# A change to a kernel

A Trainium2 kernel in raw Bass. Each change is traced through the code before it is run; then its result is given, and at the end why.

## The inputs

From the reference program:

~~~python
kernel_name = 'mk_gnn_preln_d4_gnn_r32_aa1ee0'
~~~

The reference program's inputs, by name, type and shape:

~~~text
x: float32 [625, 512]
src: int32 [10000]
dst: int32 [10000]
edge_attr_128: float32 [10000, 128]
edge_attr_4: float32 [10000, 4]
edge_attr_8: float32 [10000, 8]
edge_attr_8_n2: float32 [10000, 8]
edge_type_8: int32 [10000]
edge_weight: float32 [10000]
L0_gnn_Wqkv: float32 [512, 1536]
L0_gnn_bqkv: float32 [1536]
L0_gnn_Wo: float32 [512, 512]
L0_gnn_bo: float32 [512]
L0_gnn_ln1_g: float32 [512]
L0_gnn_ln1_b: float32 [512]
L0_gnn_W1: float32 [512, 2048]
L0_gnn_b1: float32 [2048]
L0_gnn_W2: float32 [2048, 512]
L0_gnn_b2: float32 [512]
L0_gnn_ln2_g: float32 [512]
L0_gnn_ln2_b: float32 [512]
L1_gnn_W_up0: float32 [128, 128]
L1_gnn_W_up1: float32 [128, 128]
L1_gnn_W_mlp1: float32 [8, 64]
L1_gnn_W_mlp2: float32 [64, 64]
L1_gnn_W_mlp3: float32 [64, 64]
L1_gnn_W_mlp4: float32 [64, 512]
L1_gnn_W_out0: float32 [256, 128]
L1_gnn_W_out1: float32 [256, 128]
L2_gnn_hk_W1: float32 [640, 512]
L2_gnn_hk_b1: float32 [512]
L2_gnn_hk_g: float32 [512]
L2_gnn_hk_be: float32 [512]
L2_gnn_hk_W2: float32 [512, 512]
L2_gnn_hk_b2: float32 [512]
L2_gnn_hv_W1: float32 [640, 512]
L2_gnn_hv_b1: float32 [512]
L2_gnn_hv_g: float32 [512]
L2_gnn_hv_be: float32 [512]
L2_gnn_hv_W2: float32 [512, 512]
L2_gnn_hv_b2: float32 [512]
L2_gnn_hq_W1: float32 [512, 512]
L2_gnn_hq_b1: float32 [512]
L2_gnn_hq_g: float32 [512]
L2_gnn_hq_be: float32 [512]
L2_gnn_hq_W2: float32 [512, 512]
L2_gnn_hq_b2: float32 [512]
L2_gnn_no_W1: float32 [1024, 512]
L2_gnn_no_b1: float32 [512]
L2_gnn_no_g: float32 [512]
L2_gnn_no_be: float32 [512]
L2_gnn_no_W2: float32 [512, 512]
L2_gnn_no_b2: float32 [512]
L3_gnn_W: float32 [512, 512]
L3_gnn_a_src: float32 [8, 64]
L3_gnn_a_dst: float32 [8, 64]
L3_gnn_et_emb: float32 [8, 8]
L3_gnn_ln_gamma: float32 [512]
L3_gnn_ln_beta: float32 [512]
~~~

## The kernel

This version passes the check below. Parts that the changes do not touch are left out, as marked.

~~~python
import math
from contextlib import ExitStack
import concourse.bass as bass
from concourse import mybir
F32 = mybir.dt.float32
I32 = mybir.dt.int32
BF16 = mybir.dt.bfloat16
ALU = mybir.AluOpType
ACT = mybir.ActivationFunctionType
AX = mybir.AxisListType
P = 128
NODES, D = 625, 512
NB = 5
EDGES = 10000
EP, EC = 125, 80
NT = EDGES // P + 1 + NB
# ... lines 17 to 22 stand in the diff
RW = RS + 128
F_SRC, F_DST, F_W, F_TYPE, F_A4, F_A8, F_A8N = 0, 1, 2, 3, 4, 8, 16
SEG = SLOTS // P
# ... lines 26 to 28 left out
class Env:
    pass
def hold(eng, *waits):
    waits = [(sem, value) for sem, value in waits if not (isinstance(value, int) and value <= 0)]
    for sem, value in waits:
        eng.wait_ge(sem, value)
    if waits:
        eng.nop(nofuse=True)
def turns(eng, n, body):
# ... lines 38 to 43 stand in the diff
    def __call__(self, ins):
        ins.then_inc(self.sem, 1)
        self.n += 1
    def settle(self):
        hold(self.eng, (self.sem, self.base + self.n))
# ... lines 49 to 61 left out
def ln_scalar(a, e, s, src, dst, func):
# ... lines 63 to 65 left out
    for b in range(NB):
        a.activation(dst[:, b, :], src[:, b, :], func, bias=e.nbias[:, b:b + 1],
                     scale=e.rstd[:, b:b + 1]).then_inc(s.normed, 1)
def ln_sems(e, name):
    s = Env()
    s.stats, s.aggr, s.vare, s.sd = e.sem(f"{name}_stats"), e.sem(f"{name}_aggr"), e.sem(f"{name}_vare"), e.sem(f"{name}_sd")
    s.rstd, s.norm, s.normed = e.sem(f"{name}_rstd"), e.sem(f"{name}_norm"), e.sem(f"{name}_normed")
# ... lines 73 to 77 left out
        def _(v):
            ln_vector(v, e, s, src)
        @block.scalar
        def _(a):
            ln_scalar(a, e, s, src, dst, func)
def node_linear(e, name, srcs, dstT, gb, funcT, lin, evac, ln=None):
    nc = e.nc
    s = ln_sems(e, name) if ln else None
    turned, copied = e.sem(f"{name}_turned"), e.sem(f"{name}_copied")
    summed, taken = e.sem(f"{name}_summed"), e.sem(f"{name}_taken")
# ... lines 88 to 90 left out
    R = 4
# ... lines 92 to 151 left out
    done = e.sem(f"{name}_stored")
    with e.nc.Block() as block:
        @block.sync
        def _(sp):
            for table, tile in pairs:
                sp.dma_start(table.rearrange("(b p) n -> p b n", p=P), tile).then_inc(done, 16)
            sp.wait_ge(done, 16 * len(pairs))
# ... lines 159 to 207 left out
            for tile, src in ((e.srcs, i["src"]), (e.dsts, i["dst"]), (e.kinds, i["edge_type_8"]), (e.weights, i["edge_weight"])):
# ... lines 209 to 217 left out
    fields = e.sem("fields")
    marked, used, cleared = e.sem("cnt_marked"), e.sem("cnt_used"), e.sem("cnt_cleared")
# ... lines 220 to 228 left out
            def turn(it):
                for u in range(U):
                    hold(v, (used, it * U + (u + 1)))
                    v.tensor_scalar(e.mark[:, u, :], e.nodeno[0:EP, :], e.dstf[:, bass.ds(it * U + u, 1)], None,
                                    ALU.is_equal).then_inc(marked, 1)
# ... lines 234 to 307 left out
    cols, gone = e.sem("rec_cols"), e.sem("rec_gone")
# ... lines 309 to 311 left out
            def turn(it):
                for u in range(U):
                    hold(a, (written[u], it * 16))
                    a.activation(e.recbuf[:, u, 0:RS], e.small[:, bass.ds(it * U + u, 1), :].rearrange("p a f -> p (a f)"), ACT.Copy).then_inc(staged, 1)
                    a.activation(e.recbuf[:, u, RS:RW], e.a128[:, bass.ds(it * U + u, 1), :].rearrange("p a f -> p (a f)"), ACT.Copy).then_inc(staged, 1)
# ... lines 317 to 336 left out
        def _(pe):
            pe.transpose(e.ps[0][0:NT, 0:P], e.dloc[:, :], e.ident[:, :]).then_inc(sv, 1)
# ... lines 339 to 418 left out
def segment_softmax(e, name, H, floor_zero):
    nc = e.nc
    io, sv = e.sem(f"{name}_io"), e.sem(f"{name}_steps")
    turned, ex = e.sem(f"{name}_turned"), e.sem(f"{name}_exp")
    W = H * SEG
# ... lines 424 to 430 left out
    with nc.Block() as block:
# ... lines 432 to 481 left out
        def _(a):
            a.wait_ge(ex, 1)
            a.activation(A, A, ACT.Exp).then_inc(ex, 1)
        @block.sync
        def _(sp):
            sp.dma_start(A3, e.rowd[0:H, 0:SLOTS].rearrange("h (p j) -> p h j", p=P)).then_inc(io, 16)
# ... lines 488 to 513 stand in the diff
        i = pe.transpose(ps[0:H, u * P:(u + 1) * P], lg[:, u, 0:H], e.ident[:, :])
    i.then_inc(turned, 1)
def split3(v, st, e, dst, src, width):
# ... lines 517 to 525 left out
def split_table(e, name, dst, src, width):
    with e.nc.Block() as block:
        @block.vector
        def _(v):
            split3(v, Steps(v, e.sem(f"{name}_split")), e, dst, src, width)
def at_destination(pe, e, ps, t, table, a, b):
    blk = pe.value_load(e.blki[0:1, bass.ds(t, 1)], min_val=0, max_val=NB - 1)
    for k in range(3):
        i = pe.matmul(ps, e.ohT[:, bass.ds(t * P, P)], table[:, bass.ds(blk, 1), k, a:b].rearrange("p a n -> p (a n)"),
# ... lines 535 to 576 stand in the diff
            def turn(it):
                hold(a, (turned, it + 1), (stored, it * 16))
                a.activation(e.rowb[0:H, :], e.ps[0][0:H, :], ACT.Copy).then_inc(rows, 1)
            turns(a, NI, turn)
        @block.sync
        def _(sp):
            def turn(it):
                hold(sp, (rows, it + 1))
                sp.dma_start(e.rowd[0:H, bass.ds(it * (U * P), U * P)], e.rowb[0:H, :]).then_inc(stored, 16)
            turns(sp, NI, turn)
            sp.wait_ge(stored, 16 * NI)
# ... lines 588 to 609 stand in the diff
                hold(a, (turned, it))
                a.dma_start(e.rowb[0:H, :], e.rowd2[0:H, bass.ds(it * (U * P), U * P)]).then_inc(rowin, 16)
                hold(a, (turned, it + 1))
                a.activation(e.wt[:, bass.ds(it * U, U), 0:H], e.ps[7][:, 0:U * H].rearrange("p (u h) -> p u h", u=U),
                             ACT.Copy).then_inc(wts, 1)
# ... lines 615 to 637 stand in the diff
                    i = pe.transpose(e.ps[7][:, u * H:(u + 1) * H], e.rowb[0:H, u * P:(u + 1) * P], e.ident[0:H, 0:H])
                i.then_inc(turned, 1)
            def sums(it):
                for u in range(U):
                    blk = pe.value_load(e.blki[0:1, bass.ds(it * U + u, 1)], min_val=0, max_val=NB - 1)
                    hold(pe, (oh, it * U + (u + 1)), (msg, it * U + (u + 1)))
                    pe.matmul(e.ps[6][:, bass.ds(blk * 16, H)], e.oh[:, u, :],
# ... lines 645 to 651 stand in the diff
            weights(0)
            turns(pe, NI - 1, turn)
            sums(NI - 1)
def divide_sums(e, name, H, guard, bias=None):
# ... lines 656 to 679 left out
def ffn(e):
    nc = e.nc
    M = 4 * D // P
    up, gel, down, got = e.sem("f_up"), e.sem("f_gelu"), e.sem("f_down"), e.sem("f_got")
    parts = ((0, 512), (512, NB * P))
    R = 3
# ... lines 686 to 730 left out
def l1_table(e):
    nc = e.nc
    turned, copied, summed, taken = (e.sem(f"u_{f}") for f in ("turned", "copied", "summed", "taken"))
    scale = 1.0 / math.sqrt(P) * SILU_2MOM / math.sqrt(64.0)
    with nc.Block() as block:
        @block.tensor
        def _(pe):
            for b in range(NB):
                if b >= 2:
                    pe.wait_ge(copied, b - 1)
                for c in range(4):
                    src = e.h[:, b, 0:P] if c == 0 else e.h[:, b, P:D].rearrange("p (u m) -> p m u", m=3)[:, c - 1, :]
# ... lines 743 to 753 left out
        def _(a):
            for b in range(NB):
                a.wait_ge(turned, b + 1)
                a.activation(e.hT[:, 0:4, b * P:(b + 1) * P], e.ps[b % 2].rearrange("p (c n) -> p c n", c=4),
                             ACT.Copy).then_inc(copied, 1)
        @block.vector
        def _(v):
            for b in range(NB):
                v.wait_ge(summed, b + 1)
                v.tensor_scalar(e.t0[:, b, :], e.ps[2 + b % 2][:, :], scale, None, ALU.mult).then_inc(taken, 1)
# ... lines 764 to 889 stand in the diff
        @block.vector
        def _(v):
            for b in range(NB):
                v.tensor_copy(dst[:, b, :], e.acc[:, b * D:(b + 1) * D]).then_inc(taken, 1)
            v.wait_ge(taken, NB)
def l1_out(e, first, second):
    nc = e.nc
    turned, copied, summed, taken = (e.sem(f"o_{f}") for f in ("turned", "copied", "summed", "taken"))
    scale = 1.0 / math.sqrt(2.0 * P) / 10.0
    with nc.Block() as block:
# ... lines 900 to 927 left out
        def _(v):
            for b in range(NB):
                v.wait_ge(summed, b + 1)
                ps = e.ps[2 + b % 2]
                v.scalar_tensor_tensor(out=e.x[:, b, 0:P], in0=ps[:, 0:P], scalar=scale, in1=e.x[:, b, 0:P],
                                       op0=ALU.mult, op1=ALU.add).then_inc(taken, 1)
                xv = e.x[:, b, P:D].rearrange("p (n m) -> p m n", m=3)
                v.scalar_tensor_tensor(out=xv, in0=ps[:, P:D].rearrange("p (m n) -> p m n", m=3), scalar=scale, in1=xv,
                                       op0=ALU.mult, op1=ALU.add).then_inc(taken, 1)
def l2_edges(e):
# ... lines 938 to 954 stand in the diff
            self.r = off % 2
    def steps_loop(eng, head, body, tail):
        head()
        def turn(it):
            for u in range(U):
                body(T(it, u + 2), T(it, u + 1), T(it, u), T(it, u + 3))
# ... lines 961 to 963 left out
        tail(T(0, NT - 1), T(0, NT - 2))
    with nc.Block() as block:
        @block.gpsimd
# ... lines 967 to 973 stand in the diff
                for u in range(U):
                    hold(sp, (vo, it * U + (u + 1)))
                    sp.dma_start(e.vd[bass.ds((it * U + u) * P, P), :], e.vout[:, u, :]).then_inc(vst[u], 16)
                    hold(sp, (rc, it * U + (u + 1)))
                    sp.dma_start(e.rowd[0:H, bass.ds((it * U + u) * P, P)], e.rowb[0:H, u * P:(u + 1) * P]).then_inc(rst[u], 16)
# ... lines 979 to 983 left out
        def _(pe):
# ... lines 985 to 987 left out
            def first(t):
# ... lines 989 to 997 left out
            def second(t):
# ... lines 999 to 1006 left out
            def row(t):
# ... lines 1008 to 1071 left out
        def _(v):
            def norms(t):
                at = t.n * LN
# ... lines 1075 to 1096 left out
            def product(t):
                at = t.n * (PR + 1)
                hold(v, (m2k, t.n + 1), (got[1][t.u], t.turn * 16 + 16), (rt, t.turn * U))
                v.tensor_tensor(e.prod[:, :], e.ps[5][:, :], e.qg[:, t.u, 0:D], ALU.mult).then_inc(lgr, 1)
                hold(v, (lgr, at + 1))
# ... lines 1102 to 1110 stand in the diff
                product(T(0, 0))
            def body(t1, t0, tb, t2):
                norms(t1)
                product(t0)
            def tail(t0, tb):
                product(t0)
            steps_loop(v, head, body, tail)
# ... lines 1118 to 1153 stand in the diff
                hold(a, (turned, it + 1), (stored, it * 16))
                a.activation(e.rowb[0:H, :], e.ps[0][0:H, :], ACT.Copy).then_inc(rows, 1)
            turns(a, NI, turn)
        @block.sync
        def _(sp):
            def turn(it):
                hold(sp, (rows, it + 1))
                sp.dma_start(e.rowd[0:H, bass.ds(it * (U * P), U * P)], e.rowb[0:H, :]).then_inc(stored, 16)
            turns(sp, NI, turn)
            sp.wait_ge(stored, 16 * NI)
def load(e, name, pairs, later=()):
    done = e.sem(f"{name}_loaded")
# ... lines 1166 to 1173 left out
def rows(w):
# ... lines 1175 to 1181 left out
def program(nc, i, out):
    ctx = ExitStack()
    e = Env()
    e.nc = nc
    with ctx:
        uses = {}
        def sb(name, shape, dt=F32, scope=ctx):
            uses[name] = uses.get(name, 0) + 1
            t = scope.enter_context(nc.sbuf_tensor(f"{name}_{uses[name]}", shape, dt))
            return t
        sems = Env()
        sems.scope, sems.held = ctx.enter_context(ExitStack()), []
        def sem(name):
            handle = sems.scope.enter_context(nc.semaphore(name))
# ... lines 1196 to 1203 stand in the diff
        e.landed = landed
        def renew():
            with nc.Block() as block:
                @block.gpsimd
                def _(g):
                    for handle in sems.held:
                        g.sem_clear(handle)
            sems.scope.close()
            sems.held.clear()
        def table(name, n, w):
# ... lines 1214 to 1216 left out
        e.h3d = table("h3d", 64, SLOTS)
# ... lines 1218 to 1220 left out
        e.vd = table("vd", SLOTS, D)
        e.tq = table("tq", NN, D)
        e.tv = table("tv", NN, D)
        e.ts = table("ts", NN, D)
        e.th = table("th", NN, D)
        e.tkv = table("tkv", NN, 2 * D)
        e.tq2 = table("tq2", NN, D + 16)
        e.tes = table("tes", NN, 8)
        e.dlocd = table("dlocd", NT, P)
        e.psum = ctx.enter_context(nc.psum_tensor("psum", [P, 8 * 512], F32))
        e.ps = [e.psum[:, k * 512:(k + 1) * 512] for k in range(8)]
        e.acc = e.psum[:, 0:ACC]
# ... lines 1233 to 1238 left out
        e.zeros = sb("zeros", [P, 512])
        e.lane = sb("lane", [P, P])
        e.srcI = sb("srcI", [P, NT], I32)
        e.dstI = sb("dstI", [P, NT], I32)
        e.blki = sb("blki", [P, NT], I32)
        e.dloc = sb("dloc", [P, NT])
# ... lines 1245 to 1248 left out
        e.srt = sb("srt", [P, NT, RS])
# ... lines 1250 to 1255 left out
        e.vare = sb("vare", [P, NB])
        e.sd = sb("sd", [P, NB])
# ... lines 1258 to 1262 left out
        e.lg = sb("lg", [P, U, 16])
        e.oh = sb("oh", [P, U, P])
# ... lines 1265 to 1290 left out
            e.base = sb("base", [P, NB * P], F32, sc)
# ... lines 1292 to 1297 left out
            e.blk = sb("blk", [P, NT], F32, sc)
# ... lines 1299 to 1317 left out
                def _(v):
                    v.tensor_copy(e.lowerb[:, :], e.lower[:, :]).then_inc(lowb, 1)
                    v.wait_ge(lowb, 1)
# ... lines 1321 to 1336 left out
            e.tk3 = sb("tk3", [P, NB, 3, D], BF16, s1)
# ... lines 1338 to 1382 left out
        with ExitStack() as sc:
# ... lines 1384 to 1386 left out
            e.Wm1 = sb("Wm1", [8, 64], F32, sc)
            e.Wm2 = sb("Wm2", [64, 64], F32, sc)
            e.Wm3 = sb("Wm3", [64, 64], F32, sc)
            e.Wm4 = sb("Wm4", [64, 512], F32, sc)
            e.Wo0 = sb("Wo0", [P, 2, P], F32, sc)
            e.Wo1 = sb("Wo1", [P, 2, P], F32, sc)
            e.fin = sb("fin", [P, U, 8], F32, sc)
            e.fT = sb("fT", [8, 512], F32, sc)
            e.hh1 = sb("hh1", [64, 512], F32, sc)
            e.hh2 = sb("hh2", [64, 512], F32, sc)
# ... lines 1397 to 1403 stand in the diff
                           (e.Wo0[:, :, :], rows(i["L1_gnn_W_out0"])), (e.Wo1[:, :, :], rows(i["L1_gnn_W_out1"]))])
            node_ln(e, "n1", e.x, e.h, ACT.Relu)
# ... lines 1406 to 1414 stand in the diff
        with ExitStack() as sc:
            e.hvb2 = sb("hvb2", [P, D], F32, sc)
# ... lines 1417 to 1473 left out
                    e.gkv = sb("gkv", [P, U, 2 * D], F32, s3)
                    e.qg = sb("qg", [P, U, D + 16], F32, s3)
# ... lines 1476 to 1507 left out
                    def _(v):
                        for b in range(NB):
                            v.tensor_tensor(e.x[:, b, :], e.x[:, b, :], e.h[:, b, :], ALU.add).then_inc(xh, 1)
                        v.wait_ge(xh, NB)
# ... lines 1512 to 1515 left out
        with ExitStack() as sc:
# ... lines 1517 to 1523 left out
            e.tes_ = sb("tes_", [P, NB, 8], F32, sc)
            e.ted_ = sb("ted_", [P, NB, 8], F32, sc)
# ... lines 1526 to 1533 stand in the diff
                           (e.asrc[:, :], spread(i["L3_gnn_a_src"].rearrange("h d -> (h d)"))),
                           (e.adst[:, :], spread(i["L3_gnn_a_dst"].rearrange("h d -> (h d)"))),
# ... lines 1536 to 1540 left out
                def _(pe):
                    for c in range(4):
                        for r in range(4):
                            k = pe.transpose(e.ps[c][:, r * P:(r + 1) * P], e.W3[:, r, c * P:(c + 1) * P], e.ident[:, :])
                        k.then_inc(wt_, 1)
                @block.vector
                def _(v):
                    for c in range(4):
                        v.wait_ge(wt_, c + 1)
                        v.tensor_copy(e.W3T[:, c, :], e.ps[c][:, :]).then_inc(wc_, 1)
# ... lines 1551 to 1570 left out
            fin = e.sem("fin")
            with nc.Block() as block:
                @block.vector
                def _(v):
                    for b in range(NB):
                        v.tensor_tensor(e.t0[:, b, :], e.t0[:, b, :], e.h[:, b, :], ALU.add).then_inc(fin, 1)
                    v.wait_ge(fin, NB)
            node_ln(e, "n4", e.t0, e.t1, ACT.Identity)
            stored = e.sem("stored")
            with nc.Block() as block:
# ... lines 1581 to 1591 left out
                def _(sp):
                    sp.wait_ge(fin, 4 * NB)
                    sp.dma_start(out[0:(NB - 1) * P, :].rearrange("(b p) n -> p b n", p=P), e.x[:, 0:NB - 1, :]).then_inc(stored, 16)
# ... lines 1595 to 1601 stand in the diff
        e.segA = sb("segA", [P, 16 * SEG], F32, scope)
        e.segF = sb("segF", [P, 16 * SEG], F32, scope)
# ... lines 1604 to 1619 left out
~~~

## The check

Each version is built for the chip and then run in the instruction-level simulator with its race detector on. The run must end, and the outputs must be finite and agree with the reference within bounds. A version can fail by a data race, a semaphore race, a deadlock, NaN or inf, wrong values, a read of memory that it has not written, or a refusal by the build. The simulator fills memory that was never written with NaN and refuses most reads of bytes that still belong to an earlier tile.

## Change 1, to the kernel above

~~~diff
--- before.py
+++ after.py
@@ -17,6 +17,8 @@
 U = 4
 NI = NT // U
 IS = 6
+RING = 2 * IS
+RT = RING // U
 SLOTS = NT * P
 PAD_NODE = NODES
 RS = 24
@@ -38,6 +40,12 @@
     body(0)
     with eng.Fori(1, n) as it:
         body(it)
+def ring_turns(eng, body):
+    for r in range(RT):
+        body(r, r, 0)
+    with eng.Fori(1, NI // RT) as big:
+        for r in range(RT):
+            body(big * RT + r, r, big)
 class Steps:
     def __init__(self, eng, sem, base=0):
         self.eng, self.sem, self.base, self.n = eng, sem, base, 0
@@ -488,26 +496,32 @@
             sp.wait_ge(ex, 2)
             sp.dma_start(e.rowd2[0:H, 0:SLOTS].rearrange("h (p j) -> p h j", p=P), A3).then_inc(io, 16)
             sp.wait_ge(io, 32)
-def gather_loop(g, e, name, fetches, free, got, extra=None):
+def gather_loop(g, e, name, fetches, free, got, extra=None, ring=RING, K=1):
     cols = e.sem(f"{name}_cols")
-    K, S = len(fetches), IS
+    F, S = len(fetches), IS
     def turn(it):
         for half in range(2):
             first = it * (2 * S) + half * S
             for k, (index, table, buf) in enumerate(fetches):
                 g.tensor_copy(e.idx[:, k, half, :], index[:, bass.ds(first, S)]).then_inc(cols, 1)
-            hold(g, (cols, it * (2 * K) + (half + 1) * K))
+            hold(g, (cols, it * (2 * F) + (half + 1) * F))
             for j in range(S):
-                u = (half * S + j) % U
-                hold(g, (free, first + (j + 1)))
+                u = (half * S + j) % ring
+                hold(g, (free, first * K + (j + 1 - ring) * K))
                 for k, (index, table, buf) in enumerate(fetches):
                     g.indirect_dma_start(buf[:, u, :], None, table[:, :],
                                          bass.IndirectOffsetOnAxis(ap=e.idx[:, k, half, j:j + 1], axis=0)).then_inc(got[k][u], 16)
                 if extra:
                     extra(g, first + j, u)
     turns(g, NT // (2 * S), turn)
-def gather_sems(e, name, n):
-    return [e.landed() for k in range(n)]
+class RingRows:
+    def __init__(self, e):
+        self.sems, self.base = e.ring_landed, e.ring_base.count
+        e.ring_base.count += 16 * (NT // RING)
+    def of_turn(self, r, big):
+        return [self.of_tile(r * U + u, big) for u in range(U)]
+    def of_tile(self, slot, big):
+        return (self.sems[slot], big * 16 + (self.base + 16))
 def row_transposes(pe, e, it, lg, H, lg_ready, ps, row_free, turned):
     hold(pe, (lg_ready, it + 1), (row_free, it))
     for u in range(U):
@@ -535,42 +549,46 @@
                       start=(k == 0), stop=(k == 2))
     return i
 def logits_l0(e):
-    H = 8
+    H, BANKS = 8, 6
     nc = e.nc
-    got = gather_sems(e, "a0", 1)
-    free, turned, rows, keys = e.sem("a0_free"), e.sem("a0_turned"), e.sem("a0_rows"), e.sem("a0_keys")
-    stored = e.sem("a0_stored")
+    got = RingRows(e)
+    turned, rows, keys, stored = e.sem("a0_turned"), e.sem("a0_rows"), e.sem("a0_keys"), e.sem("a0_stored")
     ready, summed, multiplied = e.sem("a0_ready"), e.sem("a0_summed"), e.sem("a0_multiplied")
+    def bank(r, u):
+        return e.ps[1 + (r * U + u) % BANKS]
     with nc.Block() as block:
         @block.gpsimd
         def _(g):
-            gather_loop(g, e, "a0", [(e.srcI, e.tq, e.gb0)], free, got)
-        @block.vector
-        def _(v):
-            v.sem_inc(free, U)
-            def turn(it):
+            gather_loop(g, e, "a0", [(e.srcI, e.tq, e.gb0)], multiplied, [got.sems])
+        @block.vector
+        def _(v):
+            def turn(it, r, big):
                 for u in range(U):
-                    hold(v, (got[0][u], it * 16 + 16), (keys, it * U + (u + 1)), (summed, it))
-                    v.tensor_tensor(e.gb2[:, u, :], e.gb0[:, u, :], e.ps[1 + u][:, :], ALU.mult).then_inc(multiplied, 1)
-                    hold(v, (multiplied, it * U + (u + 1)))
-                    v.sem_inc(free, 1)
-                hold(v, (turned, it))
+                    hold(v, got.of_tile(r * U + u, big), (keys, it * U + (u + 1)), *([(summed, it)] if u == 0 else []))
+                    v.tensor_tensor(e.gb2[:, u, :], e.gb0[:, r * U + u, :], bank(r, u)[:, :], ALU.mult).then_inc(multiplied, 1)
+                hold(v, (multiplied, it * U + U), (turned, it))
                 v.tensor_reduce(e.lg[:, :, 0:H], e.gb2[:, :, :].rearrange("p u (h d) -> p u h d", h=H), AX.X,
                                 ALU.add).then_inc(summed, 1)
                 hold(v, (summed, it + 1))
                 v.tensor_tensor(e.lg[:, :, 0:H], e.lg[:, :, 0:H], e.asum[:, bass.ds(it * U, U), :], ALU.add).then_inc(ready, 1)
-            turns(v, NI, turn)
+            ring_turns(v, turn)
         @block.tensor
         def _(pe):
-            def keys_of(it):
+            def keys_of(it, r):
                 for u in range(U):
-                    hold(pe, (multiplied, it * U - (U - 1 - u)))
-                    at_destination(pe, e, e.ps[1 + u][:, :], it * U + u, e.tk3, 0, D).then_inc(keys, 1)
-            def turn(it):
-                keys_of(it + 1)
+                    hold(pe, (multiplied, it * U + (u + 1 - BANKS)))
+                    at_destination(pe, e, bank(r, u)[:, :], it * U + u, e.tk3, 0, D).then_inc(keys, 1)
+            def turn(it, r):
+                keys_of(it + 1, (r + 1) % RT)
                 row_transposes(pe, e, it, e.lg, H, ready, e.ps[0], rows, turned)
-            keys_of(0)
-            turns(pe, NI - 1, turn)
+            keys_of(0, 0)
+            for r in range(RT):
+                turn(r, r)
+            with pe.Fori(1, NI // RT - 1) as big:
+                for r in range(RT):
+                    turn(big * RT + r, r)
+            for r in range(RT - 1):
+                turn(NI - RT + r, r)
             row_transposes(pe, e, NI - 1, e.lg, H, ready, e.ps[0], rows, turned)
         @block.scalar
         def _(a):
@@ -588,22 +606,22 @@
 def weighted_sums(e, name, H, table):
     DH = D // H
     nc = e.nc
-    got = gather_sems(e, name, 1) if table is not None else [[e.sem(f"{name}_got{u}") for u in range(U)]]
-    free, rowin, wts = e.sem(f"{name}_free"), e.sem(f"{name}_rowin"), e.sem(f"{name}_weights")
+    got = RingRows(e) if table is not None else [e.sem(f"{name}_got{r}") for r in range(RT)]
+    used, rowin, wts = e.sem(f"{name}_used"), e.sem(f"{name}_rowin"), e.sem(f"{name}_weights")
     turned, oh, msg = e.sem(f"{name}_turned"), e.sem(f"{name}_marks"), e.sem(f"{name}_msgs")
     with nc.Block() as block:
         if table is not None:
             @block.gpsimd
             def _(g):
-                gather_loop(g, e, name, [(e.srcI, table, e.gb0)], free, got)
+                gather_loop(g, e, name, [(e.srcI, table, e.gb0)], msg, [got.sems])
         else:
             @block.sync
             def _(sp):
-                def turn(it):
-                    for u in range(U):
-                        hold(sp, (free, it * U + (u + 1)))
-                        sp.dma_start(e.gb0[:, u, :], e.vd[bass.ds((it * U + u) * P, P), :]).then_inc(got[0][u], 16)
-                turns(sp, NI, turn)
+                def turn(it, r, big):
+                    hold(sp, (msg, (it - RT + 1) * U))
+                    sp.dma_start(e.gb0[:, r * U:(r + 1) * U, :],
+                                 e.vd[bass.ds(it * (U * P), U * P), :].rearrange("(u p) n -> p u n", p=P)).then_inc(got[r], 16)
+                ring_turns(sp, turn)
         @block.scalar
         def _(a):
             def turn(it):
@@ -615,23 +633,22 @@
             turns(a, NI, turn)
         @block.vector
         def _(v):
-            def turn(it):
-                hold(v, (wts, it + 1))
+            def turn(it, r, big):
+                hold(v, (wts, it + 1), *([(got[r], big * 16 + 16)] if table is None else []))
                 for u in range(U):
-                    hold(v, (got[0][u], it * 16 + 16), (free, it * U + (u + 1)))
+                    hold(v, *([got.of_tile(r * U + u, big)] if table is not None else []), (used, it * U + (u + 1 - U)))
                     v.tensor_scalar(e.oh[:, u, :], e.lane[:, :], e.dloc[:, bass.ds(it * U + u, 1)], None,
                                     ALU.is_equal).then_inc(oh, 1)
                     v.tensor_tensor(e.gb2[:, u, :].rearrange("p (h d) -> p h d", h=H),
-                                    e.gb0[:, u, :].rearrange("p (h d) -> p h d", h=H),
+                                    e.gb0[:, r * U + u, :].rearrange("p (h d) -> p h d", h=H),
                                     e.wt[:, bass.ds(it * U + u, 1), 0:H].rearrange("p a h -> p h a").to_broadcast([P, H, DH]),
                                     ALU.mult).then_inc(msg, 1)
-            turns(v, NI, turn)
+            ring_turns(v, turn)
         @block.tensor
         def _(pe):
             for b in range(NB):
                 pe.matmul(e.acc[:, b * D:(b + 1) * D], e.zeros[:, 0:P], e.zeros[:, :], start=True, stop=True)
             pe.matmul(e.ps[6][:, :], e.zeros[:, 0:P], e.zeros[:, :], start=True, stop=True)
-            pe.sem_inc(free, U)
             def weights(it):
                 hold(pe, (rowin, it * 16 + 16), (wts, it))
                 for u in range(U):
@@ -645,7 +662,7 @@
                               e.wt[:, bass.ds(it * U + u, 1), 0:H].rearrange("p a h -> p (a h)"), start=False, stop=True,
                               skip_group_check=True)
                     pe.matmul(e.acc[:, bass.ds(blk * D, D)], e.oh[:, u, :], e.gb2[:, u, :], start=False, stop=True,
-                              skip_group_check=True).then_inc(free, 1)
+                              skip_group_check=True).then_inc(used, 1)
             def turn(it):
                 weights(it + 1)
                 sums(it)
@@ -764,126 +781,203 @@
 SILU_2MOM = 1.679177
 def l1_mlp(e):
     nc = e.nc
-    stored = e.sem("m_stored")
-    sems = {f: e.sem(f"m_{f}") for f in ("fin", "ft", "ftc", "mm1", "a1", "mm2", "a2", "mm3", "a3")}
+    stored, fin, ft, ftc, mm1, a1, mm2, a2, mm3, a3 = (
+        e.sem(f"m_{f}") for f in ("stored", "fields", "turned", "copied", "mm1", "a1", "mm2", "a2", "mm3", "a3"))
+    def steps(eng, stages):
+        top = max(lead for lead, stage in stages)
+        def step(s, all_of_them=False):
+            for lead, stage in stages:
+                if all_of_them or 0 <= s + lead < NI:
+                    stage(s + lead)
+        for s in range(-top, 1):
+            step(s)
+        with eng.Fori(1, NI - top) as s:
+            step(s, True)
+        for s in range(NI - top, NI):
+            step(s)
     with nc.Block() as block:
         @block.scalar
         def _(a):
-            def turn(it):
-                hold(a, (sems["ft"], it))
-                a.activation(e.fin[:, :, :], e.srt[:, bass.ds(it * U, U), F_A8:F_A8 + 8], ACT.Copy).then_inc(sems["fin"], 1)
-                hold(a, (sems["ft"], it + 1), (sems["mm1"], it))
-                a.activation(e.fT[0:8, :], e.ps[0][0:8, :], ACT.Copy).then_inc(sems["ftc"], 1)
-                hold(a, (sems["mm1"], it + 1), (sems["mm2"], it))
-                a.activation(e.hh1[0:64, :], e.ps[1][0:64, :], ACT.Silu, scale=1.0 / math.sqrt(8.0)).then_inc(sems["a1"], 1)
-                hold(a, (sems["mm2"], it + 1), (sems["mm3"], it))
-                a.activation(e.hh2[0:64, :], e.ps[2][0:64, :], ACT.Silu, scale=SILU_2MOM / 8.0).then_inc(sems["a2"], 1)
-                hold(a, (sems["mm3"], it + 1), (stored, it * 16))
-                a.activation(e.h3[0:64, :], e.ps[3][0:64, :], ACT.Silu, scale=SILU_2MOM / 8.0).then_inc(sems["a3"], 1)
-            turns(a, NI, turn)
+            def fields(t):
+                hold(a, (ft, t))
+                a.activation(e.fin[:, :, :], e.srt[:, bass.ds(t * U, U), F_A8:F_A8 + 8], ACT.Copy).then_inc(fin, 1)
+            def turned(t):
+                hold(a, (ft, t + 1), (mm1, t))
+                a.activation(e.fT[0:8, :], e.ps[0][0:8, :], ACT.Copy).then_inc(ftc, 1)
+            def silu(t, done, used, ps, dst, by, signal):
+                hold(a, (done, t + 1), used)
+                a.activation(dst[0:64, :], ps[0:64, :], ACT.Silu, scale=by).then_inc(signal, 1)
+            steps(a, [(0, lambda t: silu(t, mm3, (stored, t * 16), e.ps[3], e.h3, SILU_2MOM / 8.0, a3)),
+                      (1, lambda t: silu(t, mm2, (mm3, t), e.ps[2], e.hh2, SILU_2MOM / 8.0, a2)),
+                      (2, lambda t: silu(t, mm1, (mm2, t), e.ps[1], e.hh1, 1.0 / math.sqrt(8.0), a1)),
+                      (3, turned), (4, fields)])
         @block.sync
         def _(sp):
             def turn(it):
-                hold(sp, (sems["a3"], it + 1))
+                hold(sp, (a3, it + 1))
                 sp.dma_start(e.h3d[:, bass.ds(it * (U * P), U * P)], e.h3[0:64, :]).then_inc(stored, 16)
             turns(sp, NI, turn)
             sp.wait_ge(stored, 16 * NI)
         @block.tensor
         def _(pe):
-            def turn(it):
-                hold(pe, (sems["fin"], it + 1), (sems["ftc"], it))
+            def turn_fields(t):
+                hold(pe, (fin, t + 1), (ftc, t))
                 for u in range(U):
                     i = pe.transpose(e.ps[0][0:8, u * P:(u + 1) * P], e.fin[:, u, :], e.ident[:, :])
-                i.then_inc(sems["ft"], 1)
-                hold(pe, (sems["ftc"], it + 1), (sems["a1"], it))
-                pe.matmul(e.ps[1][0:64, :], e.Wm1[0:8, :], e.fT[0:8, :], start=True, stop=True).then_inc(sems["mm1"], 1)
-                hold(pe, (sems["a1"], it + 1), (sems["a2"], it))
-                pe.matmul(e.ps[2][0:64, :], e.Wm2[0:64, :], e.hh1[0:64, :], start=True, stop=True).then_inc(sems["mm2"], 1)
-                hold(pe, (sems["a2"], it + 1), (sems["a3"], it))
-                pe.matmul(e.ps[3][0:64, :], e.Wm3[0:64, :], e.hh2[0:64, :], start=True, stop=True).then_inc(sems["mm3"], 1)
-            turns(pe, NI, turn)
-def l1_pass(e, name, second):
-    nc = e.nc
-    got = gather_sems(e, name, 1)
-    free, w, msg = (e.sem(f"{name}_{f}") for f in ("free", "w", "msg"))
-    hr = [e.sem(f"{name}_hid{u}") for u in range(U)]
-    scaled = e.sem(f"{name}_scaled")
-    W4 = e.Wm4[0:64, :].rearrange("p (a b n) -> p a b n", a=2, b=2)[:, :, 1 if second else 0, :]
-    K = 6 if second else 3
-    def y(t, m):
-        return e.srt[:, bass.ds(t, 1), F_A4 + m:F_A4 + m + 1].rearrange("p a f -> p (a f)")
-    with nc.Block() as block:
+                i.then_inc(ft, 1)
+            def layer(t, units, taken, ps, w, src, signal):
+                hold(pe, (units, t + 1), (taken, t))
+                pe.matmul(ps[0:64, :], w, src, start=True, stop=True).then_inc(signal, 1)
+            steps(pe, [(0, lambda t: layer(t, a2, a3, e.ps[3], e.Wm3[0:64, :], e.hh2[0:64, :], mm3)),
+                       (1, lambda t: layer(t, a1, a2, e.ps[2], e.Wm2[0:64, :], e.hh1[0:64, :], mm2)),
+                       (2, lambda t: layer(t, ftc, a1, e.ps[1], e.Wm1[0:8, :], e.fT[0:8, :], mm1)),
+                       (3, turn_fields)])
+def l1_first(e, name):
+    got = RingRows(e)
+    w, marked, msg, used = (e.sem(f"{name}_{f}") for f in ("w", "marked", "msg", "used"))
+    hr = [e.sem(f"{name}_hid{k}") for k in range(2)]
+    W = e.Wm4[0:64, :].rearrange("p (a b n) -> p a b n", a=2, b=2)[:, :, 0, :]
+    with e.nc.Block() as block:
         @block.gpsimd
         def _(g):
-            gather_loop(g, e, name, [(e.srcI, e.ts, e.gb0)], free, got)
+            gather_loop(g, e, name, [(e.srcI, e.ts, e.gb0)], msg, [got.sems], K=2)
         @block.sync
         def _(sp):
+            hidden_units(sp, e, hr, w)
+        @block.vector
+        def _(v):
+            def turn(it, r, big):
+                for u in range(U):
+                    t, slot, ps = it * U + u, r * U + u, e.ps[5 + u // 2][:, u % 2 * 2 * P:]
+                    hold(v, got.of_tile(slot, big), (w, it * 2 + (u // 2 + 1)), (used, t + (1 - U)))
+                    v.tensor_scalar(e.oh[:, u, :], e.lane[:, :], e.dloc[:, bass.ds(t, 1)], edge_y(e, t, 0), ALU.is_equal,
+                                    ALU.mult).then_inc(marked, 1)
+                    v.tensor_tensor(e.gb2[:, u, 0:P], e.gb0[:, slot, 0:P], ps[:, 0:P], ALU.mult).then_inc(msg, 1)
+                    v.tensor_tensor(e.gb2[:, u, P:D].rearrange("p (m n) -> p m n", m=3),
+                                    e.gb0[:, slot, P:D].rearrange("p (m n) -> p m n", m=3),
+                                    ps[:, None, P:2 * P].to_broadcast([P, 3, P]), ALU.mult).then_inc(msg, 1)
+            ring_turns(v, turn)
+        @block.tensor
+        def _(pe):
+            for b in range(NB):
+                pe.matmul(e.acc[:, b * D:(b + 1) * D], e.zeros[:, 0:P], e.zeros[:, :], start=True, stop=True)
+            def pair_sums(it, k):
+                for u in (2 * k, 2 * k + 1):
+                    blk = pe.value_load(e.blki[0:1, bass.ds(it * U + u, 1)], min_val=0, max_val=NB - 1)
+                    hold(pe, (marked, it * U + (u + 1)), (msg, it * (2 * U) + 2 * (u + 1)))
+                    pe.matmul(e.acc[:, bass.ds(blk * D, D)], e.oh[:, u, :], e.gb2[:, u, :], start=False, stop=True,
+                              skip_group_check=True).then_inc(used, 1)
+            radial_and_sums(pe, e, W, hr, w, msg, 4, pair_sums)
+def l1_second(e, name):
+    got = RingRows(e)
+    w, marked, w2s0, d0, d1, d2, msg, scaled, used = (
+        e.sem(f"{name}_{f}") for f in ("w", "marked", "w2s0", "dot0", "dot1", "dot2", "msg", "scaled", "used"))
+    hr = [e.sem(f"{name}_hid{k}") for k in range(2)]
+    W = e.Wm4[0:64, :].rearrange("p (a b n) -> p a b n", a=2, b=2)[:, :, 1, :]
+    PAIRS = RING // 2
+    with e.nc.Block() as block:
+        @block.gpsimd
+        def _(g):
+            gather_loop(g, e, name, [(e.srcI, e.ts, e.gb0)], d2, [got.sems])
+        @block.sync
+        def _(sp):
+            hidden_units(sp, e, hr, w)
+        @block.scalar
+        def _(a):
             def turn(it):
                 for u in range(U):
-                    hold(sp, (free, it * U + (u + 1)))
-                    sp.dma_start(e.h3r[0:64, u, :], e.h3d[:, bass.ds((it * U + u) * P, P)]).then_inc(hr[u], 16)
-            turns(sp, NI, turn)
-        @block.scalar
-        def _(a):
-            if second:
-                def turn(it):
-                    for u in range(U):
-                        hold(a, (msg, it * (K * U) + (K * u + 2)))
-                        for m in range(3):
-                            i = a.activation(e.gb2[:, u, m * P:(m + 1) * P], e.t2[:, u, :], ACT.Copy,
-                                             scale=y(it * U + u, m + 1))
-                        i.then_inc(scaled, 1)
-                turns(a, NI, turn)
-        @block.vector
-        def _(v):
-            def turn(it):
-                for u in range(U):
-                    t = it * U + u
-                    at = it * (K * U) + K * u
-                    hold(v, (got[0][u], it * 16 + 16), (free, it * U + (u + 1)), (w, it * U + (u + 1)))
-                    ps = e.ps[5 + u % 3]
-                    s0, s1 = e.gb0[:, u, 0:P], e.gb0[:, u, P:D]
-                    if not second:
-                        v.tensor_scalar(e.oh[:, u, :], e.lane[:, :], e.dloc[:, bass.ds(t, 1)], y(t, 0), ALU.is_equal,
-                                        ALU.mult).then_inc(msg, 1)
-                        v.tensor_tensor(e.gb2[:, u, 0:P], s0, ps[:, 0:P], ALU.mult).then_inc(msg, 1)
-                        v.tensor_tensor(e.gb2[:, u, P:D].rearrange("p (m n) -> p m n", m=3),
-                                        s1.rearrange("p (m n) -> p m n", m=3),
-                                        ps[:, None, P:2 * P].to_broadcast([P, 3, P]), ALU.mult).then_inc(msg, 1)
+                    hold(a, (w2s0, it * 2 + (u // 2 + 1)), (used, it * U + (u + 1 - U)))
+                    for m in range(3):
+                        i = a.activation(e.gb2[:, u, m * P:(m + 1) * P], e.t2[:, u, :], ACT.Copy,
+                                         scale=edge_y(e, it * U + u, m + 1))
+                    i.then_inc(scaled, 1)
+            turns(a, NI, turn)
+        @block.vector
+        def _(v):
+            class Pair:
+                def __init__(self, big, k):
+                    k, big = k % PAIRS, big + k // PAIRS
+                    self.n, self.t, self.slot, self.big = big * PAIRS + k, big * RING + 2 * k, 2 * k, big
+                    self.u, self.ps = 2 * k % U, e.ps[5 + k % 2].rearrange("p (t n) -> p t n", t=2)
+            def begin(p):
+                hold(v, got.of_tile(p.slot, p.big), got.of_tile(p.slot + 1, p.big), (w, p.n + 1), (used, p.t + (2 - U)),
+                     (scaled, p.t + (2 - U)))
+                for j in range(2):
+                    v.tensor_scalar(e.oh[:, p.u + j, :], e.lane[:, :], e.dloc[:, bass.ds(p.t + j, 1)], None,
+                                    ALU.is_equal).then_inc(marked, 1)
+                v.tensor_tensor(e.t2[:, p.u:p.u + 2, :], e.gb0[:, p.slot:p.slot + 2, 0:P], p.ps[:, :, 0:P],
+                                ALU.mult).then_inc(w2s0, 1)
+            def dot(p, m, before, signal):
+                if m == 0:
+                    hold(v, (msg, p.n - 1))
+                else:
+                    hold(v, (before, p.t + 2))
+                for j in range(2):
+                    row = e.gb0[:, p.slot + j, (m + 1) * P:(m + 2) * P]
+                    if m == 0:
+                        i = v.tensor_scalar(e.dot[:, p.u + j, 0, :], row, edge_y(e, p.t + j, 1), None, ALU.mult)
                     else:
-                        v.tensor_scalar(e.oh[:, u, :], e.lane[:, :], e.dloc[:, bass.ds(t, 1)], None,
-                                        ALU.is_equal).then_inc(msg, 1)
-                        v.tensor_tensor(e.t2[:, u, :], s0, ps[:, 0:P], ALU.mult).then_inc(msg, 1)
-                        v.tensor_scalar(e.dot[:, 0, :], s1[:, 0:P], y(t, 1), None, ALU.mult).then_inc(msg, 1)
-                        hold(v, (msg, at + 3))
-                        v.scalar_tensor_tensor(out=e.dot[:, 1, :], in0=s1[:, P:2 * P], scalar=y(t, 2), in1=e.dot[:, 0, :],
-                                               op0=ALU.mult, op1=ALU.add).then_inc(msg, 1)
-                        hold(v, (msg, at + 4))
-                        v.scalar_tensor_tensor(out=e.dot[:, 2, :], in0=s1[:, 2 * P:3 * P], scalar=y(t, 3), in1=e.dot[:, 1, :],
-                                               op0=ALU.mult, op1=ALU.add).then_inc(msg, 1)
-                        hold(v, (msg, at + 5))
-                        v.scalar_tensor_tensor(out=e.gb2[:, u, 3 * P:D], in0=e.dot[:, 2, :], scalar=1.0 / math.sqrt(3.0),
-                                               in1=ps[:, P:2 * P], op0=ALU.mult, op1=ALU.mult).then_inc(msg, 1)
-            turns(v, NI, turn)
+                        i = v.scalar_tensor_tensor(out=e.dot[:, p.u + j, m, :], in0=row, scalar=edge_y(e, p.t + j, m + 1),
+                                                   in1=e.dot[:, p.u + j, m - 1, :], op0=ALU.mult, op1=ALU.add)
+                    i.then_inc(signal, 1)
+            def finish(p):
+                hold(v, (d2, p.t + 2))
+                v.scalar_tensor_tensor(out=e.gb2[:, p.u:p.u + 2, 3 * P:D], in0=e.dot[:, p.u:p.u + 2, 2, :],
+                                       scalar=1.0 / math.sqrt(3.0), in1=p.ps[:, :, P:2 * P],
+                                       op0=ALU.mult, op1=ALU.mult).then_inc(msg, 1)
+            def step(p, q):
+                dot(p, 1, d0, d1)
+                if q:
+                    begin(q)
+                dot(p, 2, d1, d2)
+                if q:
+                    dot(q, 0, None, d0)
+                finish(p)
+            begin(Pair(0, 0))
+            dot(Pair(0, 0), 0, None, d0)
+            for k in range(PAIRS):
+                step(Pair(0, k), Pair(0, k + 1))
+            with v.Fori(1, NT // RING - 1) as big:
+                for k in range(PAIRS):
+                    step(Pair(big, k), Pair(big, k + 1))
+            last = NT // RING - 1
+            for k in range(PAIRS):
+                step(Pair(last, k), Pair(last, k + 1) if k + 1 < PAIRS else None)
         @block.tensor
         def _(pe):
             for b in range(NB):
                 pe.matmul(e.acc[:, b * D:(b + 1) * D], e.zeros[:, 0:P], e.zeros[:, :], start=True, stop=True)
-            pe.sem_inc(free, U)
-            def turn(it):
-                def radial(u):
-                    hold(pe, (hr[u], it * 16 + 16), (msg, it * (K * U) + (K if u == 3 else 0)))
-                    pe.matmul(e.ps[5 + u % 3][:, 0:2 * P], e.h3r[0:64, u, :], W4, start=True, stop=True).then_inc(w, 1)
-                for u in range(3):
-                    radial(u)
-                for u in range(U):
+            def pair_sums(it, k):
+                for u in (2 * k, 2 * k + 1):
                     blk = pe.value_load(e.blki[0:1, bass.ds(it * U + u, 1)], min_val=0, max_val=NB - 1)
-                    hold(pe, (msg, it * (K * U) + K * (u + 1)), *([(scaled, it * U + (u + 1))] if second else []))
+                    hold(pe, (marked, it * U + (u + 1)), (msg, it * 2 + (k + 1)), (scaled, it * U + (u + 1)))
                     pe.matmul(e.acc[:, bass.ds(blk * D, D)], e.oh[:, u, :], e.gb2[:, u, :], start=False, stop=True,
-                              skip_group_check=True).then_inc(free, 1)
-                    if u == 0:
-                        radial(3)
-            turns(pe, NI, turn)
+                              skip_group_check=True).then_inc(used, 1)
+            radial_and_sums(pe, e, W, hr, w, msg, 1, pair_sums)
+def edge_y(e, t, m):
+    return e.srt[:, bass.ds(t, 1), F_A4 + m:F_A4 + m + 1].rearrange("p a f -> p (a f)")
+def hidden_units(sp, e, hr, w):
+    def turn(it):
+        for k in range(2):
+            hold(sp, (w, it * 2 + (k - 1)))
+            sp.dma_start(e.h3r[0:64, 2 * k:2 * k + 2, :],
+                         e.h3d[:, bass.ds((it * 2 + k) * (2 * P), 2 * P)].rearrange("c (t p) -> c t p", p=P)).then_inc(hr[k], 16)
+    turns(sp, NI, turn)
+def radial_and_sums(pe, e, W, hr, w, msg, per_pair, pair_sums):
+    def radial(it, k):
+        hold(pe, (hr[k], it * 16 + 16), (msg, (it * 2 + (k - 1)) * per_pair))
+        for j in range(2):
+            i = pe.matmul(e.ps[5 + k][:, j * 2 * P:(j + 1) * 2 * P], e.h3r[0:64, 2 * k + j, :], W, start=True, stop=True)
+        i.then_inc(w, 1)
+    def turn(it):
+        for k in range(2):
+            pair_sums(it, k)
+            radial(it + 1, k)
+    for k in range(2):
+        radial(0, k)
+    turns(pe, NI - 1, turn)
+    for k in range(2):
+        pair_sums(NI - 1, k)
 def take_sums(e, name, dst):
     taken = e.sem(f"{name}_taken")
     with e.nc.Block() as block:
@@ -938,17 +1032,16 @@
     H, HD = 16, 32
     nc = e.nc
     name = "e2"
-    got = gather_sems(e, name, 2)
+    got = [e.landed() for k in range(2)]
     egot = e.landed()
     vst = [e.sem(f"{name}_vst{u}") for u in range(U)]
     rst = [e.sem(f"{name}_rst{u}") for u in range(U)]
-    (free, ta, eac, m1, added, st, vare, sdr, norm, xnr, tx, rl, m2k, m2v, vo, lgr, rt, rc) = (
-        e.sem(f"{name}_{f}") for f in ("free", "ta", "eac", "m1", "added", "steps", "vare", "sd", "norm", "xn", "tx",
+    (ta, eac, m1, added, st, vare, sdr, norm, xnr, tx, rl, m2k, m2v, vo, lgr, rt, rc) = (
+        e.sem(f"{name}_{f}") for f in ("ta", "eac", "m1", "added", "steps", "vare", "sd", "norm", "xn", "tx",
                                        "relu", "m2k", "m2v", "vout", "logits", "rowt", "rowc"))
     M1 = e.psum[:, 512:1536]
     LN = 10
     PR = 2
-    qd, qt = e.sem("e2_qd"), e.sem("e2_qt")
     class T:
         def __init__(self, it, off):
             self.n, self.u, self.turn = it * U + off, off % U, it + off // U
@@ -967,7 +1060,8 @@
         def _(g):
             def attr(g, t, u):
                 g.dma_start(e.ea[:, u, :], e.rec[bass.ds(t * P, P), RS:RW]).then_inc(egot[u], 16)
-            gather_loop(g, e, name, [(e.srcI, e.tkv, e.gkv), (e.dstI, e.tq2, e.qg)], free, got, attr)
+            gather_loop(g, e, name, [(e.srcI, e.tkv, e.gkv), (e.dstI, e.tq2, e.qg)], lgr, got, attr,
+                        ring=U, K=PR + 1)
         @block.sync
         def _(sp):
             def turn(it):
@@ -1102,9 +1196,6 @@
                 v.tensor_reduce(e.lg[:, t.u, 0:H], e.prod.rearrange("p (h d) -> p h d", h=H), AX.X, ALU.add).then_inc(lgr, 1)
                 hold(v, (lgr, at + 2))
                 v.tensor_tensor(e.lg[:, t.u, 0:H], e.lg[:, t.u, 0:H], e.qg[:, t.u, D:D + H], ALU.add).then_inc(lgr, 1)
-                hold(v, (lgr, at + 3))
-                v.sem_inc(free, 1)
-            v.sem_inc(free, U)
             def head():
                 norms(T(0, 0))
                 norms(T(0, 1))
@@ -1118,36 +1209,40 @@
 def logits_l3(e):
     H = 8
     nc = e.nc
-    got = gather_sems(e, "a3", 1)
+    got = RingRows(e)
     stored = e.sem("a3_stored")
-    free, turned, rows, ready, st, dests = (e.sem(f"a3_{f}") for f in ("free", "turned", "rows", "ready", "steps", "dests"))
+    turned, rows, ready, added, leaked, dests = (
+        e.sem(f"a3_{f}") for f in ("turned", "rows", "ready", "added", "leaked", "dests"))
     with nc.Block() as block:
         @block.gpsimd
         def _(g):
-            gather_loop(g, e, "a3", [(e.srcI, e.tes, e.sg)], free, got)
-        @block.vector
-        def _(v):
-            v.sem_inc(free, U)
-            def turn(it):
-                for u in range(U):
-                    hold(v, (got[0][u], it * 16 + 16), (dests, it + 1), (turned, it))
-                    v.tensor_tensor(e.lg2[:, u, :], e.sg[:, u, :], e.ps[1][:, u * H:(u + 1) * H], ALU.add).then_inc(st, 1)
-                    hold(v, (st, it * 5 + (u + 1)))
-                    v.sem_inc(free, 1)
+            gather_loop(g, e, "a3", [(e.srcI, e.tes, e.sg)], added, [got.sems])
+        @block.vector
+        def _(v):
+            def turn(it, r, big):
+                hold(v, *got.of_turn(r, big), (dests, it + 1))
+                v.tensor_tensor(e.lg2[:, :, :], e.sg[:, r * U:(r + 1) * U, :],
+                                e.ps[1][:, 0:U * H].rearrange("p (u h) -> p u h", u=U),
+                                ALU.add).then_inc(added, U)
+                hold(v, (added, it * U + U))
                 v.scalar_tensor_tensor(out=e.lg3[:, :, :], in0=e.lg2[:, :, :], scalar=0.2, in1=e.lg2[:, :, :],
-                                       op0=ALU.mult, op1=ALU.max).then_inc(st, 1)
-                hold(v, (st, it * 5 + 5))
+                                       op0=ALU.mult, op1=ALU.max).then_inc(leaked, 1)
+                hold(v, (leaked, it + 1), (turned, it))
                 v.tensor_tensor(e.lg[:, :, 0:H], e.lg3[:, :, :], e.fac[:, bass.ds(it * U, U), :], ALU.mult).then_inc(ready, 1)
-            turns(v, NI, turn)
+            ring_turns(v, turn)
         @block.tensor
         def _(pe):
-            def turn(it):
-                hold(pe, (st, it * 5))
+            def destinations(it):
+                hold(pe, (added, it * U))
                 for u in range(U):
                     i = at_destination(pe, e, e.ps[1][:, u * H:(u + 1) * H], it * U + u, e.ted3, 0, H)
                 i.then_inc(dests, 1)
+            def turn(it):
+                destinations(it + 1)
                 row_transposes(pe, e, it, e.lg, H, ready, e.ps[0], rows, turned)
-            turns(pe, NI, turn)
+            destinations(0)
+            turns(pe, NI - 1, turn)
+            row_transposes(pe, e, NI - 1, e.lg, H, ready, e.ps[0], rows, turned)
         @block.scalar
         def _(a):
             def turn(it):
@@ -1196,8 +1291,11 @@
             sems.held.append(handle)
             return handle
         e.sem = sem
-        sems.landed = [ctx.enter_context(nc.semaphore(f"landed{k}")) for k in range(12 * U)]
+        sems.landed = [ctx.enter_context(nc.semaphore(f"landed{k}")) for k in range(6 * U)]
         sems.lent = 0
+        e.ring_landed = [ctx.enter_context(nc.semaphore(f"ring_landed{u}")) for u in range(RING)]
+        e.ring_base = Env()
+        e.ring_base.count = 0
         def landed():
             sems.lent += U
             return sems.landed[sems.lent - U:sems.lent]
@@ -1397,7 +1495,7 @@
             e.h3 = sb("h3", [64, U * P], F32, sc)
             e.h3r = sb("h3r", [64, U, P], F32, sc)
             e.t2 = sb("t2", [P, U, P], F32, sc)
-            e.dot = sb("dot", [P, 3, P], F32, sc)
+            e.dot = sb("dot", [P, U, 3, P], F32, sc)
             e.dT = sb("dT", [P, 8, NB * P], F32, sc)
             load(e, "w1", [(e.Wup0[:, :], i["L1_gnn_W_up0"]), (e.Wup1[:, :], i["L1_gnn_W_up1"]), (e.Wm1[:, :], i["L1_gnn_W_mlp1"]),
                            (e.Wm2[:, :], i["L1_gnn_W_mlp2"]), (e.Wm3[:, :], i["L1_gnn_W_mlp3"]), (e.Wm4[:, :], i["L1_gnn_W_mlp4"]),
@@ -1406,9 +1504,9 @@
             l1_table(e)
             store_table(e, "t1", [(e.ts, e.t0[:, :, :])])
             l1_mlp(e)
-            l1_pass(e, "p1", False)
+            l1_first(e, "p1")
             take_sums(e, "p1", e.h)
-            l1_pass(e, "p2", True)
+            l1_second(e, "p2")
             take_sums(e, "p2", e.t0)
             l1_out(e, e.h, e.t0)
         renew()
@@ -1526,8 +1624,7 @@
             e.t1 = sb("t1", [P, NB, D], F32, sc)
             e.ted3 = sb("ted3", [P, NB, 3, 8], BF16, sc)
             e.rest = sb("rest", [P, NB, 8], F32, sc)
-            e.sg = sb("sg", [P, U, 8], F32, sc)
-            e.dg = sb("dg", [P, U, 8], F32, sc)
+            e.sg = sb("sg", [P, RING, 8], F32, sc)
             e.lg2 = sb("lg2", [P, U, 8], F32, sc)
             e.lg3 = sb("lg3", [P, U, 8], F32, sc)
             load(e, "w3", [(e.W3[:, :, :], rows(i["L3_gnn_W"])),
@@ -1595,7 +1692,7 @@
                     sp.dma_start(out[(NB - 1) * P:NODES, :], e.x[0:NODES - (NB - 1) * P, NB - 1, :]).then_inc(stored, 16)
                     sp.wait_ge(stored, 32)
 def edge_buffers(e, sb, scope, rows_too=True):
-    e.gb0 = sb("gb0", [P, U, D], F32, scope)
+    e.gb0 = sb("gb0", [P, RING, D], F32, scope)
     e.gb2 = sb("gb2", [P, U, D], F32, scope)
     if rows_too:
         e.wt = sb("wt", [P, NT, 16], F32, scope)
~~~

### Trace

1. Hunks in order.
- Constants: RING=12, RT=3. With NT=84 and NI=21, NT//RING=7 and NI//RT=7.
- `ring_turns`: turns 0..2 in Python, then Fori 1..6 with three turns each.
- `gather_loop`: ring depth and K; `RingRows` over 12 shared semaphores.
- `logits_l0`: banks 1..6, `free` gone.
- `weighted_sums`: `used`, a 12-slot gb0, a 4-tile vd load.
- `l1_mlp`: skewed stages.
- `l1_pass` becomes `l1_first` and `l1_second`; h3r moves in pairs.
- `l2_edges`: `lgr` frees the slots.
- `logits_l3`: one add per turn, `then_inc(added, U)`.
- Pools: gb0 grows by 16 KiB and dot by 4.5 KiB; sg grows, dg goes; landed shrinks from 48 to 24 plus 12.

2. Gather slots. `hold(g, (free, first * K + (j + 1 - ring) * K))`: tile 0 gives -11K and tile 11 gives 0, both dropped by `hold`. Tile 12 waits K, tile 83 waits 72K. Tile t needs tile t-12 consumed, and both use slot t%12. Closed.

3. Landed counts. `big * 16 + (self.base + 16)`: each slot receives 7 DMAs per pass, 112 in all, matching `16 * (NT // RING)`. Six visible users (a0, p1, p2, a3, two table sums at most) reach 672. The semaphores sit in `ctx`, not in `held`, so `renew` leaves them alone. One DMA per slot is in flight, so the warning about two DMAs sharing a semaphore does not apply. `l2_edges` borrows 3*4 of 24; other calls to `landed` are not printed.

4. Are gather indices overwritten too early? `e.idx[:, k, half, :]` is rewritten at turn 1, half 0, with no wait on the landing of tiles 0..5. With ring 4, the last hold before the rewrite (tile 11) implied tiles through 7 consumed. With ring 12 it implies nothing. This protection is really lost.
What reads the index? The Trainium skill's DMA page says that on the gpsimd path Q7 code computes the descriptors, so an index is needed when they are generated, before the data moves. Between DMAs 0..5 and the rewrite, Pool runs the half 1 copy and waits on `cols`, then issues DMAs 6..11. The GPSIMD page warns that consecutive Pool instructions are no barrier between cores, so on the chip this order is looser than a semaphore. If the detector holds the index bytes until the DMA lands, this is a race. If it takes them as read at generation on Pool, it is ordered. Nothing printed settles which, so this stays open.

5. `logits_l0`. `1 + (r * U + u) % BANKS` is 1+t%6, since 12 is a multiple of 6. PE waits `multiplied >= t-5` before writing tile t's bank, so tile t-6 has been read. For tile 6, it waits 1. PE turns: 0..2, 3..17, 18 and 19, then the transposes of 20; keys reach turn 20. Vector overwrites gb2 after `(summed, it)` and lg after `(turned, it)`. DVE and PE never share a live bank. Closed.

6. `weighted_sums`. Tile t waits `used >= t-3`, so tile t-4's last matmul has read oh and gb2. The sync load waits `(it - RT + 1) * U`: dropped for 0..2, 4 at it=3, 72 at it=20. `got[r]` expects 16*(big+1), one DMA per turn. The source `(u p) n -> p u n` keeps partitions in dim 0 of the SBUF side. Removing the PE `sem_inc` exposes no accumulator, because the zero matmuls still precede the sums on PE.

7. `l1_mlp`, first trips. ACT runs fields(0); PE turns fields 0; ACT runs turned(0), fields(1). PE runs mm1(0), which needs ftc 1, then turn_fields(1). ACT runs hh1(0), turned(1), fields(2). PE runs mm2(0), mm1(1), turn_fields(2); ACT runs hh2(0), hh1(1), turned(2), fields(3). Each wait names something earlier on the other queue. In the middle, s=10, ACT does h3(10), hh2(11), hh1(12), turned(13), fields(14); the loop ends at s=16 with fields(20). The tail s=17..20 filters stages at NI. hh1, hh2, fT, fin and banks 0..3 each have a reuse wait with value t, and h3 one with value t * 16. No cycle.

8. `l1_first`. `msg` rises 2 per tile, and the gather uses K=2. `radial(it, k)` waits (2it+k-1)*4: for pair 2 that is 4, so pair 0 has been read from bank 5. Sync waits `w >= 2it+k-1` before reusing h3r: pair 2 waits 1. `pair_sums` waits `msg` 2(t+1). Two 256-column matmuls fill one 2 KiB bank; the second `start=True` clears bits, not the first's data, and neither half is accumulated again. Turns 0..19 plus the tail use radial 0..20.

9. `l1_second`. Vector order is dot(p,1), begin(q), dot(p,2), dot(q,0), finish(p). begin(q) for pair 2 waits `used` 2 and `scaled` 2, both from pair 0, whose finish was issued one step before. Its `w` of 3 comes from radial pair 2, after pair 0's sums on PE and with `msg >= 1`. No cycle. dot(q,0) waits `msg >= q.n-1`, so finish(q-2) has read the same dot slots. t2 is guarded by `scaled`. Fori covers big 1..5, and `Pair(big, 6)` becomes (big+1, 0); the last step passes None.
The gather waits on `d2` only, while t2's operation also read the slot. That read is earlier on Vector, and the PSUM page gives Vector as strict FIFO with engine-attached updates at completion. Sound on that basis, though `w2s0` is not itself waited by Pool.

10. `l2_edges`. `lgr` rises 3 per tile and K=3, ring=4: tile t waits 3(t-3), which is tile t-4's three steps. The dropped `(lgr, at + 3)` wait guarded only the `sem_inc`; prod's last read is covered by `(lgr, at + 2)`. The transposer's wait on lg is left out and unchanged.

11. `logits_l3`. `added` rises by 4 per turn; PE waits 4*it before rewriting bank 1, and v waits 4*it+4. lg3 is rewritten after `added` of this turn, which is later on Vector than the previous multiply. lg waits `turned`. PE issues destinations(it+1) before the transposes of it and needs only `added` from turn it. The increment of 4 from a compute instruction is unusual: the Trainium skill's overview says compute semaphores go by 1. A refusal by the builder is possible but not shown.

12. Space: growth of 16 KiB, and 20.5 KiB in the L1 scope; the scope totals are left out, so no sum can be formed.

13. Weighing. All slot, bank and count arithmetic closes, with no deadlock. The riskiest new access is the rewrite of `e.idx` in step 4. What orders it is the `hold(g, (cols, ...))` of the other half plus descriptor generation on Pool, not a landing wait. If it fails, a data race there comes first. A pass is the somewhat likelier forecast.

Verdict before the run: it passes the check (chance of passing: 60 in 100).

### Result

The version failed with a data race.

~~~text
RaceCondition: Single-core race (core 0)
WRITE(idx_1) without proper synchronization with prior op READ(idx_1) that updates ring_landed0 to 16, but this WRITE only waited on ring_landed0 >= 0.
Prior Instruction I-1268 :  PL DMACopy out=[dt.float32@gb0_1_set:[[6144, 128], [1, 512]]] in=[dt.float32@d_tq_set:[[512, 640], [1, 512]], dt.int32@idx_1_set:[[24, 128], [1, 1]], R[Pool_last_index_1266]] queue=qPoolDynamic mode=Copy oob_is_err=True cce_op=AluOpType.bypass single_packet=False ant_dge_precooked=False  update:S[ring_landed0]+=16
Current Instruction I-1310 :  PL TensorCopy out=[dt.int32@idx_1_set:[[24, 128], [1, 6]]] in=[dt.int32@srcI_1_set:R[Pool_tmp_1315][[84, 128], [1, 6]]]  update:S[a0_cols]++1
~~~

## Trying a fix

Step 4 names this fault and leaves it open. `I-1268` is tile 0's gather, reading `idx_1` until `ring_landed0` reaches 16; `I-1310` is turn 1's half 0 copy, ordered only after 0. The copy needs its half's six old tiles consumed: `free` at `(first - S) * K`.

~~~diff
--- before.py
+++ after.py
@@ -503,4 +503,5 @@
         for half in range(2):
             first = it * (2 * S) + half * S
+            hold(g, (free, first * K - S * K))
             for k, (index, table, buf) in enumerate(fetches):
                 g.tensor_copy(e.idx[:, k, half, :], index[:, bass.ds(first, S)]).then_inc(cols, 1)
~~~

At `first` 12 the copy waits 6K, so tiles 0 to 5 are consumed, each after its landing wait; values -6K and 0 are dropped. Twelve tiles are already issued, enough for every consumer to reach six, even `added` in steps of four and the pairs of `l1_second`. With `ring=U` the older waits already imply it. What remains is a fault hidden later, such as `w2s0` in step 9. Chance of passing: 85 in 100.

The patched version passed the check.

The passing run confirms that the added `hold` before the copy orders the refill; it does not test the patch on a chip. The order is real, since consumers wait for landing first. It asks for more than the two rules need: at tile 12 Pool now waits for six consumed tiles, where the slot itself needs one consumed and the index half only six landed. A wait on the landings in `got`, or more index buffers beside the two halves, would be other places to mend.

## Why change 1 failed

The rule comes from the simulator's report: the index bytes of an indirect DMA count as read until the DMA's landing semaphore has its full count. The `cols` hold orders only copies.

The kernel before the change seeded `free` with 4 and waited for 12 at tile 11. That meant eight tiles consumed, 0 to 5 among them, each after its landing wait.

Harm on a chip is unclear.

The trace in hindsight. Step 4 found the exact access and the lost protection ("With ring 12 it implies nothing"), then left it open. Step 13 leaned to a pass by naming the `cols` hold "plus descriptor generation on Pool, not a landing wait" as the order. That assumed that the DMA's index operand is released at generation. The printed code gives the DMA one completion signal, `.then_inc(got[k][u], 16)`, and step 4 had itself called the point unsettled.

Step 3 says "Six visible users" but lists four plus "two table sums at most", whose calls are not printed; the four alone give 448.

Step 11's doubt about `then_inc(added, U)` was not the fault: the patched version still has it and passes build and simulator.

To carry over. When a gather ring is deepened and its slot waits loosened, recount every other buffer those waits protected. Here each refill of an index half needed to be ordered after the landings of the six gathers that read its old indices, directly or through their consumers, and the slot waits of a 12-tile ring lag too far behind to supply that.
